# A change to a kernel

A Trainium2 kernel in raw Bass. Each change is traced through the code before it is run; then its result is given, and at the end why.

## The inputs

From the reference program:

~~~python
kernel_name = 'mk_decoder_preln_d1_seqx_r4_d37e57'
~~~

The reference program's inputs, by name, type and shape:

~~~text
x: float32 [4, 1024, 256]
ctx_1024: float32 [4, 77, 256]
L0_attn_time_decay: float32 [64]
L0_attn_time_first: float32 [64]
L0_attn_W_key: float32 [64, 256]
L0_attn_W_value: float32 [64, 256]
L0_attn_W_output: float32 [256, 64]
L0_attn_W_shift: float32 [256, 256]
L0_attn_shift_gate: float32 [256]
L0_attn_ln_w: float32 [256]
L0_attn_ln_b: float32 [256]
L0_xattn_wq: float32 [256, 256]
L0_xattn_bq: float32 [256]
L0_xattn_wk: float32 [256, 256]
L0_xattn_bk: float32 [256]
L0_xattn_wv: float32 [256, 256]
L0_xattn_bv: float32 [256]
L0_xattn_wo: float32 [256, 256]
L0_xattn_bo: float32 [256]
L0_ffn_Wg: float32 [16, 256]
L0_ffn_bg: float32 [16]
L0_ffn_Wgu: float32 [16, 256, 512]
L0_ffn_bgu: float32 [16, 512]
L0_ffn_Wd: float32 [16, 256, 256]
L0_ffn_bd: float32 [16, 256]
~~~

## The kernel

This version passes the check below. Parts that the changes do not touch are left out, as marked.

~~~python
from contextlib import ExitStack
import concourse.bass as bass
from concourse import mybir
ALU = mybir.AluOpType
ACT = mybir.ActivationFunctionType
AX = mybir.AxisListType
F32 = mybir.dt.float32
F16 = mybir.dt.float16
I32 = mybir.dt.int32
U32 = mybir.dt.uint32
ds = bass.ds
P = 128
D = 256
DC = D // P
B, T, KEYS = 4, 1024, 77
NTOK = B * T
# ... lines 17 to 19 left out
S = 64
HEADS, HD = 16, 16
HG = 8
GK = HG * KEYS
NCH = -(-GK // P)
LAST = GK - (NCH - 1) * P
GT = 4
GTOK = GT * P
GROUPS = TILES // GT
NEXP, TOPK, E = 16, 2, 256
# ... lines 30 to 58 left out
C_BQ, C_BK = _cols(DC), _cols(DC)
# ... lines 60 to 63 left out
Q_WK, Q_WV, Q_BV, Q_CTX = 0, DC * D, 2 * DC * D, 2 * DC * D + D
Q_ALL = Q_CTX + DC * B * KEYS
# ... lines 66 to 73 stand in the diff
WEX = 2 * PIECES * PW
# ... lines 75 to 81 stand in the diff
            return ctx.enter_context(nc.sbuf_tensor(name, shape, dt))
        def sem(name):
            return ctx.enter_context(nc.semaphore(name))
        X = sb("X", [P, TILES, D], F32)
# ... lines 86 to 97 stand in the diff
        ON16 = sb("ON16", [P, P], F16)
        BEX = sb("BEX", [P, F + E], F16)
# ... lines 100 to 107 left out
        AR = sb("AR", [P, 9744], F32)
        def ar(at, n, dt=F32):
            v = AR[:, at:at + n]
            return v if dt == F32 else v.bitcast(dt)
# ... lines 112 to 118 left out
        ST = ar(8704, 2 * GTOK).rearrange("p (h t) -> p h t", h=2)
        PB = ar(0, NCH * GTOK).rearrange("p (n t) -> p n t", n=NCH)
# ... lines 121 to 128 stand in the diff
        META = ar(4100, IN * 2).rearrange("p (b w) -> p b w", b=IN)
        CG = ar(1028, 2 * E).rearrange("p (b e) -> p b e", b=2)
        CT = ar(1540, 2 * E).rearrange("p (b e) -> p b e", b=2)
        CU = ar(2052, 2 * E).rearrange("p (b e) -> p b e", b=2)
        CGD = ar(2564, 2 * E).rearrange("p (b e) -> p b e", b=2)
        GH = ar(3076, E, F16).rearrange("p (b c t) -> p b c t", b=2, c=DC)
        GL = ar(3332, E, F16).rearrange("p (b c t) -> p b c t", b=2, c=DC)
# ... lines 136 to 149 left out
        Y01 = w_words[:, 0:TOPK * TILES * D].rearrange("p (i k d) -> p i k d", k=TOPK, i=TILES)
# ... lines 151 to 156 stand in the diff
        SCR = spare(7, 1)[:, F + E:]
# ... lines 158 to 161 left out
        XN = [tiles(ar(0, 16 * D)), tiles(w2[:, 0:16 * D])]
        XNT = [turned(ar(4096, 16 * D)), turned(w2[:, 16 * D:])]
        XST = [halves(ar(4096, 16 * D)), halves(w2[:, 16 * D:])]
        RS = sb("RS", [P, 2, 2, 16], F32)
        MVQ = sb("MVQ", [P, TILES, 2], F32)
        RSQ = sb("RSQ", [P, 2, TILES], F32)
        STAT3 = sb("STAT3", [P, GT, 6], F32)
# ... lines 169 to 175 stand in the diff
        I8 = sb("I8", [P, GT, 8], U32)
# ... lines 177 to 185 left out
        SC = [bank(0), bank(1)]
        MXP = bank(2, 2)
        NUM, DEN = bank(4), bank(5)
        WA, WB = bank(6), bank(7)
        WK = [WA, WB]
        MXB = MXP[:, :].rearrange("p (b n) -> p b n", b=2)
        TRA, SHA, KVA, OUA = [SC[0], SC[1]], [MXB[:, 0], MXB[:, 1]], [NUM, DEN], [WA, WB]
        LGP, UPP, ONP = MXB[:, 0, 320:384], MXB[:, 0, 384:448], MXB[:, 1, 384:448]
        MTP = [MXB[0:2 * HEADS, h, 320:448].bitcast(F16) for h in range(2)]
        GUP, GTP, YP = [MXB[:, 0], MXB[:, 1]], [NUM, DEN], [WA, WB]
# ... lines 196 to 205 stand in the diff
        names += """xq_r t_mm xqT_r q_mm qh_r ql_r mx_mm mx_r mh_s mh_r mt_mm mT_r sc_mm exp_r pv_mm rec_s at_r
            xb_r out_mm x2_r""".split()
# ... lines 208 to 213 left out
        SCT = [s["sct0"], s["sct1"]]
        RINS = [s[f"rin{i}"] for i in range(IN)]
# ... lines 216 to 222 stand in the diff
                      for h in range(2)]
# ... lines 224 to 231 left out
        def _(sp):
            def xload(q):
                sp.dma_start(X[:, 8 * q:8 * q + 8, :], x_t[:, 8 * q:8 * q + 8, :]).then_inc(XIN[q], 16)
            xload(0)
            sp.dma_start(CST[:, :], cst).then_inc(s["cst_in"], 16)
            xload(1)
            xload(2)
# ... lines 239 to 277 stand in the diff
            sp.dma_start(xs_rows[NEXP * CAP:XS_ROWS, :], PAD).then_inc(s["pads0"], 16)
            sp.wait_ge(s["pads0"], 16 * (NEXP // 2 + 1))
            sp.wait_ge(s["pads1"], 16 * (NEXP // 2))
# ... lines 281 to 309 left out
        def _(pool):
            n1 = [0]
            def c1(ins):
                n1[0] += 1
                ins.then_inc(s["consts1"], 1)
            def sel(v, op, base, pattern, cm, fill=0.0):
                pool.wait_ge(s["consts1"], n1[0])
                c1(pool.affine_select(out=v, in_=v, compare_op=op, fill=fill, base=base, pattern=pattern,
                                      channel_multiplier=cm))
# ... lines 319 to 324 left out
            def root(mv, rs, k, scale=1.0, alone=False):
# ... lines 326 to 334 left out
                return pool.tensor_scalar(rs[:, 1], rs[:, 1], -1.0, 0.0, ALU.mult, ALU.add)
# ... lines 336 to 346 stand in the diff
            c1(pool.iota(TOK[:, :], [[P, TILES]], base=0, channel_multiplier=1))
            pool.wait_ge(s["consts1"], n1[0])
# ... lines 349 to 355 left out
            pool.tensor_copy(RUN[:, 0, :], ECAP[:, :]).then_inc(s["consts_ready"], 1)
# ... lines 357 to 374 left out
            def split(n, q):
                pool.wait_ge(s["w_hi"], n + 1).then_inc(s["pool_past"], 1)
                w = W16[:, ds(n, 1), :, :].rearrange("p a v w -> p (a v) w")
                pool.tensor_tensor(w[:, 1], STG[:, q], w[:, 0], ALU.subtract).then_inc(s["w_split"], 1)
# ... lines 379 to 402 stand in the diff
                root(MVQ[:, 8 * u:8 * u + 8], RSQ[:, :, 8 * u:8 * u + 8], 8 + u).then_inc(s["rsq_r"], 1)
            def add_bo(g):
                pool.wait_ge(s["xq_r"], 4 * g + 4)
                for j in range(GT):
                    xt = X[:, ds(g * GT + j, 1), :].rearrange("p a d -> p (a d)")
                    ins = pool.tensor_tensor(xt, xt, CST[:, C_BO:C_BO + D], ALU.add)
# ... lines 409 to 418 left out
            def scatter(g, par):
                pool.wait_ge(s["lo_r"], g + 1).then_inc(s["pool_past"], 1)
                pool.wait_ge(s["slot_r"], g + 1).then_inc(s["pool_past"], 1)
                for j in range(GT):
                    for k in range(TOPK):
                        pool.indirect_dma_start(
                            xs_rows, bass.IndirectOffsetOnAxis(ap=SLOT[:, par, k, j:j + 1], axis=0),
                            RB[:, par, j, :], None, bounds_check=XS_ROWS - 1, oob_is_err=True)\
                            .then_inc(SCT[par], 16)
# ... lines 428 to 443 stand in the diff
                    kcur(b + 1, nextk)
            body(0, 0, 0, False, False, nextk=1)
# ... lines 446 to 450 left out
            body(GROUPS - 1, B - 1, 1, nxt=False)
            body(GROUPS, B, 0, attn=False)
# ... lines 453 to 459 stand in the diff
                pool.indirect_dma_start(
                    y_rows, bass.IndirectOffsetOnAxis(ap=NIX[:, k:k + 1], axis=0), CY[:, k, :], None,
                    bounds_check=TOPK * NTOK - 1, oob_is_err=False).then_inc(YSC[k], 16)
# ... lines 463 to 470 left out
        def _(act):
            act.wait_ge(s["cst_in"], 16)
            act.activation(CST[:, C_GATE:C_GATE + D], CST[:, C_GATE:C_GATE + D], ACT.Tanh, scale=0.5)\
# ... lines 474 to 481 stand in the diff
                act.wait_ge(s["w_scaled"], n + 1).then_inc(s["act_past"], 1)
                act.activation(W16[:, ds(n, 1), 0, :].rearrange("p a w -> p (a w)"), STG[:, q], ACT.Copy)\
                    .then_inc(s["w_hi"], 1)
            def norm_a(p, k, stage, n):
                src = X[:, 16 * p + k, :] if stage == 0 else XN[p][:, k, :]
                act.activation(XN[p][:, k, :], src, ACT.Identity, scale=RS[:, p, 0, n:n + 1],
                               bias=RS[:, p, 1, n:n + 1]).then_inc(s["a_nrm"], 1)
# ... lines 489 to 511 left out
            def wkv_exp(w):
                act.wait_ge(s["a_kv"], w + 1)
                if w:
                    act.wait_ge(s["a_scan"], w)
                act.activation(TW, KVA[0][:, :], ACT.Tanh, scale=0.5, bias=SMALL[:, 5:6]).then_inc(s["a_tanh"], 1)
                act.wait_ge(s["a_tanh"], w + 1)
                act.activation(TW, TW, ACT.Exp, scale=SMALL[:, 4:5], bias=SMALL[:, 4:5]).then_inc(s["a_exp"], 1)
# ... lines 519 to 528 left out
            act.wait_ge(s["kv_bias_ready"], 1)
# ... lines 530 to 539 stand in the diff
                        act.wait_ge(s["t_mm"], 2 * g).then_inc(s["act_past"], 1)
                    if not isinstance(g, int) or g >= 3:
                        act.wait_ge(s["lo_r"], g - 2).then_inc(s["act_past"], 1)
                        act.wait_ge(s["t3_mm"], 2 * (g - 2)).then_inc(s["act_past"], 1)
# ... lines 544 to 546 left out
            def evac_t(g):
                for r in range(2):
                    act.wait_ge(s["t_mm"], 2 * g + r + 1)
                    act.activation(XQT[:, :, 2 * r * P:2 * (r + 1) * P],
                                   WK[r][:, :].rearrange("p (j c t) -> p c j t", j=2, c=DC),
                                   ACT.Copy).then_inc(s["xqT_r"], 1)
# ... lines 553 to 559 stand in the diff
                for h in range(2):
# ... lines 561 to 571 stand in the diff
                for j in range(GT):
                    act.activation(X3[:, j, :], X[:, ds(g * GT + j, 1), :].rearrange("p a d -> p (a d)"),
# ... lines 574 to 591 left out
            def body(g, b, par, out=True, log=True, attn=True, nxt=True):
                first = isinstance(g, int) and g == 0
                if attn:
                    for c in range(NCH):
                        exps(g, 0, c, first)
                        if nxt and c < GT:
# ... lines 598 to 606 stand in the diff
                    for c in range(NCH):
                        exps(g, 1, c)
                if out:
                    norm_3(g - 1)
                    rows_hi(g - 1, 1 - par, b - 1 + par)
                if nxt:
                    evac_q(g + 1, 1 - par)
# ... lines 614 to 622 stand in the diff
                    evac_t3(g - 1)
            act.wait_ge(s["a_kv"], 2)
# ... lines 625 to 633 left out
            with act.Fori(1, B - 1) as b:
                body(b * 2, b, 0)
                body(b * 2 + 1, b, 1)
            body(GROUPS - 2, B - 1, 0)
# ... lines 638 to 643 stand in the diff
            def c_gh(n, q):
# ... lines 645 to 651 left out
                act.activation(CY[:, k], YP[k % 2][:, 0:D], ACT.Copy, scale=1.0 / YS).then_inc(s["cy_r"], 1)
# ... lines 653 to 658 stand in the diff
            for n in range(2, IN):
# ... lines 660 to 675 left out
        def _(pe):
            def turn_a(u, p, k):
# ... lines 678 to 680 left out
                for c in range(DC):
                    mm = pe.transpose(TRA[u % 2][:, c * P:(c + 1) * P], XN[p][:, k, c * P:(c + 1) * P], ID32[:, :])
                mm.then_inc(s["a_turn"], 1)
            def shift(p, turns):
                for n, k in enumerate(ORDER):
# ... lines 686 to 689 left out
                    for c in range(DC):
                        mm = pe.matmul(SHA[n % 2][:, 0:D], XNT[p][:, c, o * P:(o + 1) * P], cst_w(C_WSH, D, c),
# ... lines 692 to 770 left out
            def turn(src, ready, g, mm_sem):
                for r in range(2):
                    pe.wait_ge(ready, 4 * g + 2 * (r + 1))
                    for j in range(2):
                        for c in range(DC):
                            at = (j * DC + c) * P
                            mm = pe.transpose(WK[r][:, at:at + P], src[:, 2 * r + j, c * P:(c + 1) * P], ID32[:, :])
# ... lines 778 to 784 left out
            def s1_q(g):
                pe.wait_ge(s["xqT_r"], 2 * g + 2)
                for m in range(DC):
                    for c in range(DC):
                        mm = pe.matmul(WK[m][:, :], CST[:, C_WQ + c * D + m * P:C_WQ + c * D + (m + 1) * P],
                                       XQT[:, c, :], start=(c == 0), stop=(c == DC - 1))
                    mm.then_inc(s["q_mm"], 1)
            def s1_max(g, par, b, bp):
                for u in range(16):
                    j, m, half = u // 4, u // 2 % 2, u % 2
                    if u == 0:
                        pe.wait_ge(s["qh_r"], 2 * g + 2)
# ... lines 797 to 845 stand in the diff
            def s2_out(g):
                pe.wait_ge(s["at_r"], 2 * g + 2)
                if isinstance(g, int) and g == 0:
                    pe.wait_ge(s["ql_r"], 4)
                else:
                    pe.wait_ge(s["x3T_r"], 2 * g)
                for j in range(GT):
                    for c in range(DC):
                        mm = pe.matmul(WK[j // 2][:, (j % 2) * D:(j % 2 + 1) * D], AT[:, c, j * P:(j + 1) * P],
# ... lines 855 to 861 left out
            def s3_logits(g):
                pe.wait_ge(s["x3T_r"], 2 * g + 2)
                for j in range(GT):
                    for c in range(DC):
                        mm = pe.matmul(LGP[:, j * NEXP:(j + 1) * NEXP], X3T[:, c, j * P:(j + 1) * P],
                                       cst_w(C_WG, NEXP, c), start=(c == 0), stop=(c == DC - 1))
                mm.then_inc(s["lg_mm"], 1)
            def s3_prefix(g):
                pe.wait_ge(s["ms_r"], g + 1)
                ms = MS16[:, :, :].rearrange("p j e -> p (j e)")
                pe.matmul(UPP, UP16[:, :], ms, start=True, stop=True)
# ... lines 873 to 886 stand in the diff
                    s3_prefix(g - 2)
                if attn:
                    s2_pv(g, b, 0)
                if nxt:
                    s1_q(g + 1)
                if attn:
                    if log and nxt:
# ... lines 894 to 900 stand in the diff
                if out:
# ... lines 902 to 920 stand in the diff
            s3_prefix(GROUPS - 1)
            pe.wait_ge(s["c_tabe"], 19)
            pe.wait_ge(s["run_s"], 5 * GROUPS)
            pe.matmul(NUM[:, 0:P], ON16[:, :], DIAG, start=True, stop=True).then_inc(s["c_mm"], 1)
# ... lines 925 to 938 left out
            def c_gu(n, k, t, e):
# ... lines 940 to 947 left out
                for c in range(DC):
                    mm = pe.matmul(GUP[q], XTS[:, k, 2 + c], w_at(e, c * 2 * PW, F), start=False,
# ... lines 950 to 998 left out
        def _(dve):
# ... lines 1000 to 1003 left out
                dve.tensor_copy(SMALL[:, 6:7], WA[:, 401:402]).then_inc(s["kv_bias_ready"], 1)
# ... lines 1005 to 1023 left out
            def biases():
# ... lines 1025 to 1030 left out
                dve.tensor_scalar(br[:, F:F + E], br[:, F:F + E], YS / ONE, None, ALU.mult).then_inc(s["bex_s"], 1)
                dve.wait_ge(s["bex_s"], 1)
                dve.tensor_copy(bx, br).then_inc(s["bex_s"], 1)
                dve.wait_ge(s["bex_s"], 2)
                dve.tensor_tensor(br, br, bx, ALU.subtract).then_inc(s["bex_s"], 1)
# ... lines 1036 to 1038 left out
                dve.tensor_copy(mlo, MK[0:2 * NEXP, 1:2]).then_inc(s["bex_s"], 1)
                dve.wait_ge(s["bex_s"], 4)
                dve.tensor_scalar(br, br, mlo, None, ALU.mult).then_inc(s["bex_s"], 1)
# ... lines 1042 to 1059 stand in the diff
                    for k in range(8 * q, 8 * q + 8):
                        ins = dve.bn_stats(STAT[:, p, k, :], X[:, 16 * p + k, :])
# ... lines 1062 to 1126 left out
            dve.tensor_scalar(gate, gate, -0.5, 0.5, ALU.mult, ALU.add).then_inc(s["wsh_done"], 1)
            dve.wait_ge(s["etf_exp"], 2)
            dve.tensor_scalar(SMALL[:, 2:4], CST[:, C_BK:C_BK + DC], 0.25, None, ALU.mult)
            dve.tensor_scalar(SMALL[:, 4:5], SMALL[:, 1:2], -0.5, None, ALU.mult).then_inc(s["small_ready"], 1)
# ... lines 1131 to 1144 left out
            stats_q(1)
# ... lines 1146 to 1153 stand in the diff
                    dve.wait_ge(s["mx_mm"], 16 * g + (u + 1))
                    dve.tensor_reduce(MX[:, j, m * HG + 4 * half:m * HG + 4 * half + 4],
                                      MXB[:, half, 0:GK // 2].rearrange("p (h k) -> p h k", k=KEYS),
# ... lines 1157 to 1166 stand in the diff
                dve.reciprocal(AT[:, m], DEN[:, :]).then_inc(s["rec_s"], 1)
                dve.wait_ge(s["rec_s"], 2 * g + (m + 1))
                dve.tensor_tensor(AT[:, m], AT[:, m], NUM[:, :], ALU.mult).then_inc(s["at_r"], 1)
# ... lines 1170 to 1215 left out
            def s3_slots(g, par):
# ... lines 1217 to 1231 left out
                for q in range(TOPK):
                    ins = dve.tensor_tensor(MS[:, q], MS[:, q], LG[:, :, :], ALU.mult)
                ins.then_inc(s["sl_s"], 1)
                dve.wait_ge(s["sl_s"], g + 1)
# ... lines 1236 to 1242 stand in the diff
                    s2_x2(g - 1)
                    s3_stats(g - 1)
                if log:
                    s3_slots(g - 2, par)
                if attn:
                    s2_attn(g, 0)
                if nxt:
# ... lines 1250 to 1269 stand in the diff
            s3_logits(GROUPS - 1, 1, B - 1)
            s3_slots(GROUPS - 1, 1)
            dve.wait_ge(s["lo_r"], GROUPS)
            dve.wait_ge(s["pos_s"], GROUPS)
# ... lines 1274 to 1406 left out
    wexp = np.concatenate([by_part(apart(a["L0_ffn_Wgu"])), by_part(a["L0_ffn_Wd"])], 2)
    wexp = wexp.reshape(NEXP, P, PIECES, PW).transpose(0, 2, 1, 3).reshape(NPIECE, P, PW)
# ... lines 1409 to 1419 left out
~~~

## The check

Each version is built for the chip and then run in the instruction-level simulator with its race detector on. The run must end, and the outputs must be finite and agree with the reference within bounds. A version can fail by a data race, a semaphore race, a deadlock, NaN or inf, wrong values, a read of memory that it has not written, or a refusal by the build. The simulator fills memory that was never written with NaN and refuses most reads of bytes that still belong to an earlier tile.

## Change 1, to the kernel above

~~~diff
--- before.py
+++ after.py
@@ -66,8 +66,16 @@
 PW = 512
 PIECES = 3
 NPIECE = NEXP * PIECES
-A_PIECES = 2 * PIECES
-assert A_PIECES + 2 * PIECES * (NTOK // 512 - 1) == NPIECE
+A_EXP = 4
+A_PIECES = A_EXP * PIECES
+B_PIECES = A_PIECES + GROUPS * PIECES
+C_HALF = (B_PIECES + NPIECE) // 2
+PAIRS = HEADS // 2
+PK = 64
+RK = KEYS - PK
+PKW = 2 * PK + 32
+QROWS = 3 * 32 + 4
+KV_DMAS = 2 + 1 + 3 * PAIRS + 2 * GT
 A_ROOTS = 12
 assert DC * F == 2 * PW and DC * E == PW
 W_DOWN, LOW = 2 * 2 * PW, PW
@@ -75,7 +83,6 @@
 def build_decoder(nc, x, cst, kvc, wexp, bexp, out):
     xs_rows = nc.dram_tensor("xs_rows", (XS_ROWS, ROW), F32, kind="Internal").ap()
     y_rows = nc.dram_tensor("y_rows", (TOPK * NTOK, D), F32, kind="Internal").ap()
-    v_flat = nc.dram_tensor("v_flat", (B, HEADS // HG, GK, HD), F32, kind="Internal").ap()
     ctx = ExitStack()
     with ctx:
         def sb(name, shape, dt):
@@ -86,12 +93,12 @@
         W16 = sb("W16", [P, NPIECE, 2, PW], F16)
         CST = sb("CST", [P, C_ALL], F32)
         KRAW = sb("KRAW", [P, 2, DC, B, KEYS], F16)
-        KCUR = sb("KCUR", [P, 2, DC, 2, HG, KEYS], F16)
-        VFLAT = sb("VFLAT", [P, DC, NCH, HD], F32)
-        VCUR = sb("VCUR", [P, DC, NCH, 2, 2, HD], F32)
-        MV = sb("MV", [P, NCH, 2, 2, HD], F32)
+        KCUR = sb("KCUR", [P, 2, DC, HG, KEYS], F16)
+        KS = sb("KS", [P, PAIRS, B, PKW], F16)
+        DMP = sb("DMP", [P, 2, HD], F32)
+        DMR = sb("DMR", [P, GT, 2, HD], F32)
         MK = sb("MK", [P, HG], F16)
-        IND = sb("IND", [2 * HEADS, HEADS * KEYS], F16)
+        MK2 = sb("MK2", [P, 4, 2], F16)
         ID32 = sb("ID32", [P, P], F32)
         ID16 = sb("ID16", [P, P], F16)
         UP16 = sb("UP16", [P, P], F16)
@@ -121,8 +128,8 @@
         XQ = ar(2560, GT * D).rearrange("p (k d) -> p k d", k=GT)
         XQT = ar(3584, DC * GTOK).rearrange("p (c t) -> p c t", c=DC)
         X3, X3T = XQ, XQT
-        QH = ar(4608, DC * GTOK, F16).rearrange("p (b c t) -> p b c t", b=2, c=DC)
-        QL = ar(5632, DC * GTOK, F16).rearrange("p (b c t) -> p b c t", b=2, c=DC)
+        QH = ar(4608, DC * GTOK // 2, F16).rearrange("p (c t) -> p c t", c=DC)
+        QL = ar(5632, DC * GTOK // 2, F16).rearrange("p (c t) -> p c t", c=DC)
         AT = ar(6656, DC * GTOK).rearrange("p (c t) -> p c t", c=DC)
         RB = ar(7680, 2 * GT * ROW).rearrange("p (b k w) -> p b k w", b=2, k=GT)
         XTS = ar(0, IN * D, F16).rearrange("p (b v t) -> p b v t", b=IN, v=4)
@@ -151,6 +158,11 @@
         def spare(e, n):
             return w_words[:, e * WEX // 2:(e + n) * WEX // 2]
         KVC = spare(NEXP - 2, 2)
+        QS = KVC[:, 0:DC * GT * GTOK // 2].bitcast(F16).rearrange("p (m i t) -> p m i t", m=DC, i=GT)
+        VP = KVC[:, 2048:2048 + B * PAIRS * 2 * HD].rearrange("p (b n w) -> p b n w", b=B, n=PAIRS)
+        VR = CST[:, 0:B * DC * P].rearrange("p (b m w) -> p b m w", b=B, m=DC)
+        KM = spare(5, 1)[:, 0:DC * B * PKW].bitcast(F16).rearrange("p (v m b k) -> p v m b k", v=2, m=DC, b=B)
+        PAT = spare(5, 1)[:, DC * B * PKW:DC * B * PKW + PKW // 2].bitcast(F16)
         VSB = spare(6, 1)[0:KEYS, 0:B * D].rearrange("p (b e) -> p b e", b=B)
         KTMP = spare(6, 1)[:, B * D:B * D + B * KEYS]
         BRAW = spare(7, 1)
@@ -169,7 +181,7 @@
         MVA3 = sb("MVA3", [P, GT, 2], F32)
         RS3 = sb("RS3", [P, 2, GT], F32)
         MX = sb("MX", [P, GT, HEADS], F32)
-        MH = sb("MH", [P, GT, 2 * HEADS], F16)
+        MH = sb("MH", [P, GT, HEADS, 2], F16)
         MT = sb("MT", [2 * HEADS, GTOK], F16)
         LG = sb("LG", [P, GT, NEXP], F32)
         M8 = sb("M8", [P, GT, 8], F32)
@@ -196,10 +208,10 @@
         def cst_w(c0, n, c):
             return CST[:, c0 + c * n:c0 + (c + 1) * n]
         names = []
-        names += """cst_in kvc_in bex_in xin0 xin1 xin2 xin3 w_in0 w_in1 v_out v_in sct0 sct1 pads0 pads1 rin0 rin1 rin2 rin3 xts0 xts1 xts2 xts3
+        names += """cst_in kvc_in bex_in xin0 xin1 xin2 xin3 w_in kv_in qs0 qs1 sct0 sct1 pads0 pads1 rin0 rin1 rin2 rin3 xts0 xts1 xts2 xts3
             ysc0 ysc1 ysc2 ysc3 y_in0 y_in1 y_in2 y_in3 y_in4 y_in5 y_in6 y_in7 out_done""".split()
-        names += """consts1 consts_ready ind_ready small_ready gate_tanh etf_exp wsh_ready wsh_done wkv_ready
-            kv_bias_ready k_mm k_hi k_tmp k_ready kcur_r v_mm v_sb vcur_r bex_s bex_ready w_scaled w_hi
+        names += """consts1 consts_ready km_s km_r vr_z small_ready gate_tanh etf_exp wsh_ready wsh_done wkv_ready
+            kv_bias_ready k_mm k_hi k_tmp k_ready kcur_r v_mm v_sb bex_s bex_ready w_scaled w_hi
             w_split""".split()
         names += """a_stat a_aggr a_rs a_nrm a_turn a_ev a_sh a_xg a_xs a_stat2 a_aggr2 a_rs2 a_kv a_tanh a_exp
             a_wkv a_scan a_out a_x1 stq vaq rsq_r root_s""".split()
@@ -216,7 +228,7 @@
         XTIN = [s[f"xts{i}"] for i in range(IN)]
         YSC = [s[f"ysc{i}"] for i in range(IN)]
         XIN = [s[f"xin{i}"] for i in range(4)]
-        WIN = [s["w_in0"], s["w_in1"]]
+        QSIN = [s["qs0"], s["qs1"]]
         YIN = [s[f"y_in{i}"] for i in range(YCH)]
         block = ctx.enter_context(nc.Block())
         HALF_TILES = [[bb * TPB + SHIFT_TILES * h + j for bb in range(2) for j in range(SHIFT_TILES)]
@@ -239,39 +251,61 @@
             xload(3)
             sp.dma_start(KVC[:, 0:Q_ALL], kvc).then_inc(s["kvc_in"], 16)
             sp.dma_start(BRAW[0:2 * NEXP, 0:F + E], bexp).then_inc(s["bex_in"], 16)
-            def wload(e, q, h):
-                if not (isinstance(h, int) and h == 0):
-                    sp.wait_ge(WIN[q], 16 * h)
+            def wload(e):
+                if not (isinstance(e, int) and e == 0):
+                    sp.wait_ge(s["w_in"], 16 * e)
                 sp.dma_start(w_words[:, ds(e * (PIECES * PW), PIECES * PW)].rearrange("p (n w) -> p n w", w=PW),
-                             wexp[ds(e * PIECES, PIECES)].rearrange("n p w -> p n w")).then_inc(WIN[q], 16)
-            for h in range(3):
-                wload(2 * h, 0, h)
-                wload(2 * h + 1, 1, h)
+                             wexp[ds(e * PIECES, PIECES)].rearrange("n p w -> p n w")).then_inc(s["w_in"], 16)
+            for e in range(A_EXP):
+                wload(e)
+            def kv_in(dst, src):
+                sp.dma_start(dst, src).then_inc(s["kv_in"], 16)
+            sp.wait_ge(s["consts_ready"], 1)
             sp.wait_ge(s["v_sb"], B)
-            for b in range(B):
+            for i in range(2):
+                kv_in(VP[PK * i:PK * (i + 1), :, :, HD * i:HD * (i + 1)].rearrange("p b n e -> p (b n) e"),
+                      VSB[0:PK].rearrange("p b (n w) -> p (b n) w", n=PAIRS)[:, :, HD * i:HD * (i + 1)])
+            sp.wait_ge(s["km_r"], 1)
+            kv_in(KS[3 * 32:QROWS].rearrange("p n b k -> p (n b) k"),
+                  PAT[3 * 32:QROWS].unsqueeze(1).broadcast_to([QROWS - 3 * 32, PAIRS * B, PKW]))
+            for m in range(DC):
+                for i in range(GT):
+                    for t, v in enumerate((0, 1, 0)):
+                        kv_in(KS[32 * t:32 * t + 32, m * GT + i].rearrange("p b k -> p (b k)"),
+                              KM[32 * i:32 * i + 32, v, m].rearrange("p b k -> p (b k)"))
+            sp.wait_ge(s["a_kv"], 4)
+            sp.wait_ge(s["vr_z"], 1)
+            for i in range(GT):
+                for h in range(2):
+                    at, col = 32 * i + RK * h, (2 * i + h) * HD
+                    kv_in(VR[at:at + RK].rearrange("p b m w -> p (b m) w")[:, :, col:col + HD],
+                          VSB[PK:KEYS].rearrange("p b (m w) -> p (b m) w", m=DC)[:, :, col:col + HD])
+            sp.wait_ge(s["kv_in"], 16 * KV_DMAS)
+            wload(A_EXP)
+            wload(A_EXP + 1)
+            sp.wait_ge(s["vaq"], 2)
+            sp.wait_ge(s["bex_ready"], 1)
+            def q_stack(g):
                 for m in range(DC):
-                    sp.dma_start(v_flat[b, m].rearrange("(h k) e -> k h e", k=KEYS),
-                                 VSB[:, b, m * P:(m + 1) * P].rearrange("p (h e) -> p h e", h=HG))\
-                        .then_inc(s["v_out"], 16)
-            sp.wait_ge(s["v_out"], 16 * B * DC)
-            def vload(b, first=False):
-                if not first:
-                    sp.wait_ge(s["vcur_r"], b)
+                    sp.wait_ge(s["ql_r"], 2 * g + (m + 1))
+                    if not (isinstance(g, int) and g == 0):
+                        sp.wait_ge(s["sc_mm"], g * (2 * NCH) - (1 - m) * NCH)
+                    for i in range(GT):
+                        for t, q in enumerate((QH, QH, QL)):
+                            sp.dma_start(QS[32 * t:32 * t + 32, m, i], q[32 * i:32 * i + 32, m]).then_inc(QSIN[m], 16)
+                sp.wait_ge(s["mT_r"], g + 1)
                 for m in range(DC):
-                    v = v_flat[ds(b, 1), m].rearrange("a n e -> (a n) e")
-                    sp.dma_start(VFLAT[:, m, 0:NCH - 1, :],
-                                 v[0:(NCH - 1) * P, :].rearrange("(n p) e -> p n e", p=P)).then_inc(s["v_in"], 16)
-                    sp.dma_start(VFLAT[0:LAST, m, NCH - 1, :], v[(NCH - 1) * P:GK, :]).then_inc(s["v_in"], 16)
-            vload(0, True)
-            sp.wait_ge(s["a_kv"], 4)
-            sp.wait_ge(s["vaq"], 2)
-            sp.wait_ge(s["ind_ready"], 1)
-            sp.wait_ge(s["bex_ready"], 1)
-            with sp.Fori(3, NEXP // 2) as h:
-                wload(h * 2, 0, h)
-                wload(h * 2 + 1, 1, h)
-            with sp.Fori(1, B) as b:
-                vload(b)
+                    for i in range(GT):
+                        n = m * GT + i
+                        sp.dma_start(QS[3 * 32:QROWS, m, i], MT[4 * n:4 * n + 4]).then_inc(QSIN[m], 16)
+            q_stack(0)
+            wload(A_EXP + 2)
+            with sp.Fori(1, GROUPS) as g:
+                q_stack(g)
+                wload(g + (A_EXP + 2))
+            sp.wait_ge(s["pv_mm"], 2 * GROUPS)
+            for e in range(A_EXP + 2 + GROUPS, NEXP):
+                wload(e)
             sp.wait_ge(s["c_tab"], 1)
             sp.wait_ge(s["pad_r"], 2)
             pads(sp, 0)
@@ -336,11 +370,13 @@
             c1(pool.memset(MK[:, :], 1.0))
             sel(MK[:, :], ALU.is_ge, 0, [[-HD, HG]], 1)
             sel(MK[:, :], ALU.is_ge, HD - 1, [[HD, HG]], -1)
-            c1(pool.memset(MV[:, :, :, :, :].rearrange("p a b c d -> p (a b c d)"), 1.0))
-            for v in range(2):
-                pat = [[P - 2 * KEYS, NCH], [-KEYS, 2], [0, HD]]
-                sel(MV[:, :, v], ALU.is_ge, 2 * KEYS * v, pat, 1)
-                sel(MV[:, :, v], ALU.is_ge, (KEYS - 1) - 2 * KEYS * v, [[-a, n] for a, n in pat], -1)
+            c1(pool.memset(DMP[:, :, :].rearrange("p a e -> p (a e)"), 1.0))
+            sel(DMP[:, :, :], ALU.is_ge, 0, [[-PK, 2], [0, HD]], 1)
+            sel(DMP[:, :, :], ALU.is_ge, PK - 1, [[PK, 2], [0, HD]], -1)
+            c1(pool.memset(DMR[:, :, :, :].rearrange("p i a e -> p (i a e)"), 1.0))
+            sel(DMR[:, :, :, :], ALU.is_ge, 0, [[-32, GT], [-RK, 2], [0, HD]], 1)
+            sel(DMR[:, :, :, :], ALU.is_ge, RK - 1, [[32, GT], [RK, 2], [0, HD]], -1)
+            c1(pool.memset(VP[:, :, :, :].rearrange("p b n w -> p (b n w)"), 0.0))
             c1(pool.memset(ON16[:, :], 1.0))
             c1(pool.memset(UP16[:, :], 1.0))
             sel(UP16[:, :], ALU.is_gt, 0, [[1, P]], -1)
@@ -379,24 +415,42 @@
             roots_2(1)
             def kcur(b, bp):
                 if not (isinstance(b, int) and b < 2):
-                    pool.wait_ge(s["sc_mm"], (b - 1) * (4 * NCH))
+                    pool.wait_ge(s["mx_mm"], (b - 1) * 32)
                 for m in range(DC):
-                    for v in range(2):
-                        ins = pool.tensor_tensor(
-                            KCUR[:, ds(bp, 1), m, v].rearrange("p a h k -> p (a h) k"),
-                            KRAW[:, v, m, ds(b, 1), :].broadcast_to([P, HG, KEYS]),
-                            MK[:, :].unsqueeze(2).broadcast_to([P, HG, KEYS]), ALU.mult)
+                    ins = pool.tensor_tensor(
+                        KCUR[:, ds(bp, 1), m].rearrange("p a h k -> p (a h) k"),
+                        KRAW[:, 0, m, ds(b, 1), :].broadcast_to([P, HG, KEYS]),
+                        MK[:, :].unsqueeze(2).broadcast_to([P, HG, KEYS]), ALU.mult)
                 ins.then_inc(s["kcur_r"], 1)
-            ind2 = SCR[0:2 * HEADS, 0:HEADS * KEYS // 2].bitcast(F16)
-            for v, base in ((IND[:, :], 0), (ind2, KEYS * HEADS)):
-                c1(pool.memset(v, 1.0))
-                sel(v, ALU.is_ge, base, [[1, HEADS * KEYS]], -KEYS)
-                sel(v, ALU.is_ge, (KEYS - 1) - base, [[-1, HEADS * KEYS]], KEYS)
-            pool.wait_ge(s["consts1"], n1[0])
-            pool.tensor_tensor(IND[:, :], IND[:, :], ind2, ALU.add).then_inc(s["ind_ready"], 1)
+            def km(n, ins):
+                ins.then_inc(s["km_s"], 1)
+                pool.wait_ge(s["km_s"], n)
+            km(1, pool.tensor_tensor(MK2[:, 0:2], MK[:, 0:4].rearrange("p (i a) -> p i a", a=2),
+                                     MK[:, 4:8].rearrange("p (i a) -> p i a", a=2), ALU.add))
+            km(2, pool.tensor_tensor(MK2[:, 2], MK2[:, 0], MK2[:, 1], ALU.add))
+            km(3, pool.memset(PAT, 1.0))
+            km(4, pool.memset(PAT[:, 2 * KEYS:PKW], 0.0))
+            for at, n in ((0, PK), (2 * PK, RK)):
+                pool.affine_select(out=PAT[:, at:at + n], in_=PAT[:, at:at + n], compare_op=ALU.is_ge, fill=0.0,
+                                   base=97, pattern=[[0, n]], channel_multiplier=-1)
+                pool.affine_select(out=PAT[:, at + n:at + 2 * n], in_=PAT[:, at + n:at + 2 * n],
+                                   compare_op=ALU.is_ge, fill=0.0, base=-98, pattern=[[0, n]], channel_multiplier=1)
+            km(5, pool.memset(KM[:, :, :, :, 2 * KEYS:PKW].rearrange("p v m b k -> p (v m b) k"), 0.0))
             pool.wait_ge(s["k_ready"], DC)
             kcur(0, 0)
-            for n in range(A_PIECES):
+            for v in range(2):
+                for m in range(DC):
+                    for at, k0, n in ((0, 0, PK), (2 * PK, PK, RK)):
+                        ins = pool.tensor_tensor(
+                            KM[:, v, m, :, at:at + 2 * n].rearrange("p b (a k) -> p b a k", a=2),
+                            KRAW[:, v, m, :, k0:k0 + n].unsqueeze(2).broadcast_to([P, B, 2, n]),
+                            MK2[:, 2].unsqueeze(1).unsqueeze(3).broadcast_to([P, B, 2, n]), ALU.mult)
+            ins.then_inc(s["km_r"], 1)
+            for n in range(A_PIECES // 2):
+                split(n, n % 2)
+            pool.wait_ge(s["a_kv"], 4)
+            pool.memset(CST[:, 0:B * DC * P], 0.0).then_inc(s["vr_z"], 1)
+            for n in range(A_PIECES // 2, A_PIECES):
                 split(n, n % 2)
             for u in range(4):
                 pool.wait_ge(s["vaq"], u // 2 + 1)
@@ -428,16 +482,15 @@
             def body(g, b, par, out=True, log=True, attn=True, nxt=True, nextk=None):
                 if attn:
                     add_bo(g)
-                if attn and nxt:
-                    for k in range(PIECES):
-                        split(g * (2 * PIECES) + (A_PIECES + k), k % 2)
+                if attn:
+                    for k in range(2):
+                        split(g * PIECES + (A_PIECES + k), (par + k) % 2)
                 if out:
                     root3(g - 1)
                 if log:
                     scatter(g - 2, par)
-                if attn and nxt:
-                    for k in range(PIECES, 2 * PIECES):
-                        split(g * (2 * PIECES) + (A_PIECES + k), k % 2)
+                if attn:
+                    split(g * PIECES + (A_PIECES + 2), par)
                 if out:
                     low_rows(g - 1, 1 - par)
                 if nextk is not None:
@@ -453,7 +506,11 @@
             pool.memset(PAD, 0.0).then_inc(s["pad_r"], 1)
             pool.wait_ge(s["pad_r"], 1)
             pool.memset(PAD[:, D:D + 1], float(FAR)).then_inc(s["pad_r"], 1)
+            for n in range(B_PIECES, C_HALF):
+                split(n, n % 2)
             scatter(GROUPS - 1, 1)
+            for n in range(C_HALF, NPIECE):
+                split(n, n % 2)
             def y_scatter(n, k):
                 pool.wait_ge(s["nix_r"], n + 1).then_inc(s["pool_past"], 1)
                 pool.wait_ge(s["cy_r"], n + 1).then_inc(s["pool_past"], 1)
@@ -474,8 +531,8 @@
                 .then_inc(s["gate_tanh"], 1)
             act.activation(SMALL[:, 0:1], CST[:, C_TD:C_TD + 1], ACT.Exp).then_inc(s["etf_exp"], 1)
             act.activation(SMALL[:, 1:2], CST[:, C_TF:C_TF + 1], ACT.Exp).then_inc(s["etf_exp"], 1)
-            def whi(n, q, e_sem, loaded):
-                act.wait_ge(e_sem, loaded).then_inc(s["act_past"], 1)
+            def whi(n, q, loaded):
+                act.wait_ge(s["w_in"], loaded).then_inc(s["act_past"], 1)
                 if not (isinstance(n, int) and n < 2):
                     act.wait_ge(s["w_split"], n - 1).then_inc(s["act_past"], 1)
                 act.activation(STG[:, q], w_words[:, ds(n * PW, PW)], ACT.Copy, scale=WSC).then_inc(s["w_scaled"], 1)
@@ -530,10 +587,12 @@
             wkv_exp(0)
             stage_2(1, 1)
             wkv_exp(1)
-            wkv_exp(2)
-            for n in range(A_PIECES):
-                whi(n, n % 2, WIN[n // PIECES], 16)
-            wkv_exp(3)
+            for w in range(2, 4):
+                for n in range(3 * w - 6, 3 * w - 3):
+                    whi(n, n % 2, 16 * (n // PIECES + 1))
+                wkv_exp(w)
+            for n in range(6, A_PIECES):
+                whi(n, n % 2, 16 * (n // PIECES + 1))
             def norm_q(g, j, first=False):
                 if j == 0:
                     if not first:
@@ -553,7 +612,7 @@
             def evac_q(g, par):
                 for m in range(DC):
                     act.wait_ge(s["q_mm"], 2 * g + m + 1)
-                    act.activation(QH[:, par, m], WK[m][:, :], ACT.Identity, bias=CST[:, C_BQ + m:C_BQ + m + 1])\
+                    act.activation(QH[:, m], WK[m][:, :], ACT.Identity, bias=CST[:, C_BQ + m:C_BQ + m + 1])\
                         .then_inc(s["qh_r"], 1)
             def evac_m(g):
                 act.wait_ge(s["mt_mm"], g + 1)
@@ -561,11 +620,10 @@
                     ins = act.activation(MT[:, h * 2 * P:(h + 1) * 2 * P], MTP[h], ACT.Copy)
                 ins.then_inc(s["mT_r"], 1)
             def exps(g, m, c, first=False):
-                rows = P if c < NCH - 1 else LAST
                 act.wait_ge(s["sc_mm"], g * (2 * NCH) + (m * NCH + c + 1))
                 if c == 0 and not first:
                     act.wait_ge(s["pv_mm"], 2 * g + m)
-                act.activation(PB[0:rows, c, :], SC[(m * NCH + c) % 2][0:rows, :], ACT.Exp)\
+                act.activation(PB[:, c, :], SC[(m * NCH + c) % 2][:, :], ACT.Exp)\
                     .then_inc(s["exp_r"], 1)
             def norm_3(g):
                 act.wait_ge(s["rs3_r"], g + 1)
@@ -598,9 +656,9 @@
                             norm_q(g + 1, c)
                 if log:
                     pair_exp(g - 2)
-                if attn and nxt:
-                    for k in range(PIECES):
-                        whi(g * (2 * PIECES) + (A_PIECES + k), k % 2, WIN[0], g * 16 + 32)
+                if attn:
+                    for k in range(2):
+                        whi(g * PIECES + (A_PIECES + k), (par + k) % 2, g * 16 + 16 * (A_EXP + 1))
                 if nxt:
                     evac_t(g + 1)
                 if attn and not nxt:
@@ -614,9 +672,8 @@
                 if attn and nxt:
                     for c in range(NCH):
                         exps(g, 1, c)
-                        if c >= NCH - PIECES:
-                            k = c + 2 * PIECES - NCH
-                            whi(g * (2 * PIECES) + (A_PIECES + k), k % 2, WIN[1], g * 16 + 32)
+                if attn:
+                    whi(g * PIECES + (A_PIECES + 2), par, g * 16 + 16 * (A_EXP + 1))
                 if nxt:
                     evac_m(g + 1)
                 if out:
@@ -638,6 +695,8 @@
             body(GROUPS - 1, B - 1, 1, nxt=False)
             body(GROUPS, B, 0, attn=False, nxt=False)
             pair_exp(GROUPS - 1)
+            for n in range(B_PIECES, C_HALF):
+                whi(n, n % 2, 16 * (n // PIECES + 1))
             def c_tanh(n, q):
                 act.wait_ge(s["cg_r"], n + 1)
                 act.activation(CT[:, q], CG[:, q], ACT.Tanh, scale=ALPHA / 2).then_inc(s["ctanh_r"], 1)
@@ -653,6 +712,8 @@
             act.wait_ge(s["c_tab"], 1)
             act.wait_ge(s["pad_r"], 2)
             pads(act, 1)
+            for n in range(C_HALF, NPIECE):
+                whi(n, n % 2, 16 * (n // PIECES + 1))
             c_tanh(0, 0)
             c_tanh(1, 1)
             c_gh(0, 0)
@@ -797,49 +858,46 @@
                         pe.wait_ge(s["kcur_r"], b + 1)
                     if not (isinstance(g, int) and g == 0 and u < 2):
                         pe.wait_ge(s["mx_r"], 16 * g + (u - 1))
-                    pe.matmul(MXB[:, half, 0:GK // 2], QH[:, par, m, j * P:(j + 1) * P],
-                              KCUR[:, ds(bp, 1), m, 0, 4 * half:4 * half + 4].rearrange("p a h k -> p (a h k)"),
+                    pe.matmul(MXB[:, half, 0:GK // 2], QH[:, m, j * P:(j + 1) * P],
+                              KCUR[:, bp, m, 4 * half:4 * half + 4].rearrange("p h k -> p (h k)"),
                               start=True, stop=True).then_inc(s["mx_mm"], 1)
                     yield
             def s1_mt(g):
                 pe.wait_ge(s["mh_r"], g + 1)
                 for j in range(GT):
-                    mm = pe.transpose(MTP[j // 2][:, j % 2 * P:(j % 2 + 1) * P], MH[:, j, :], ID16[:, :])
+                    mm = pe.transpose(MTP[j // 2][:, j % 2 * P:(j % 2 + 1) * P], MH[:, j].rearrange("p h v -> p (h v)"),
+                                      ID16[:, :])
                 mm.then_inc(s["mt_mm"], 1)
-            def s2_scores(g, par, bp, m, c, units=iter(())):
-                if m == 0 and c == 0:
-                    pe.wait_ge(s["mT_r"], g + 1)
-                    pe.wait_ge(s["ql_r"], 2 * g + 2)
-                rows = P if c < NCH - 1 else LAST
-                if not (isinstance(g, int) and g == 0 and m == 0 and c < 2):
+            def s2_scores(g, b, m, c):
+                if c == 0:
+                    pe.wait_ge(QSIN[m], (3 * GT + GT) * 16 * (g + 1))
+                    if g == 0:
+                        pe.wait_ge(s["kv_in"], 16 * KV_DMAS)
+                if not (g == 0 and m == 0 and c < 2):
                     pe.wait_ge(s["exp_r"], g * (2 * NCH) + (m * NCH + c - 1))
-                o = SC[(m * NCH + c) % 2][0:rows, :]
-                kk = KCUR[:, ds(bp, 1), m].rearrange("p a v h k -> p (a v) (h k)")
-                kh, kl = kk[:, 0, c * P:c * P + rows], kk[:, 1, c * P:c * P + rows]
-                ind = IND[:, m * GK + c * P:m * GK + c * P + rows]
-                pe.matmul(o, ind, MT[:, :], start=True, stop=False)
-                next(units, None)
-                pe.matmul(o, kh, QL[:, par, m], start=False, stop=False)
-                next(units, None)
-                pe.matmul(o, kl, QH[:, par, m], start=False, stop=False)
-                next(units, None)
-                pe.matmul(o, kh, QH[:, par, m], start=False, stop=True).then_inc(s["sc_mm"], 1)
-                next(units, None)
+                o = SC[(m * NCH + c) % 2]
+                if c < GT:
+                    mm = pe.matmul(o[:, :], KS[0:QROWS, m * GT + c, b, 0:P], QS[0:QROWS, m, c], start=True, stop=True)
+                else:
+                    for i in range(GT):
+                        mm = pe.matmul(o[32 * i:32 * i + 32, :], KS[0:QROWS, m * GT + i, b, P:PKW],
+                                       QS[0:QROWS, m, i], start=True, stop=True)
+                mm.then_inc(s["sc_mm"], 1)
             def s2_pv(g, b, m, units=iter(())):
                 pe.wait_ge(s["exp_r"], g * (2 * NCH) + (m + 1) * NCH)
-                if m == 0:
-                    pe.wait_ge(s["vcur_r"], b + 1)
-                if not (isinstance(g, int) and g == 0 and m == 0):
+                if not (g == 0 and m == 0):
                     pe.wait_ge(s["at_r"], 2 * g + m)
-                for o, w in ((NUM, VCUR[:, m]), (DEN, MV)):
-                    for v in range(2):
-                        for j in range(4):
-                            rows = P if j + v < NCH - 1 else LAST
-                            mm = pe.matmul(o[32 * j:32 * j + 32, :],
-                                           w[0:rows, j + v, v].rearrange("p a e -> p (a e)"),
-                                           PB[0:rows, j + v, :], start=(v == 0), stop=(v == 1))
-                        if (o, v) != (DEN, 1):
-                            next(units, None)
+                dmp, dmr = DMP[:, :, :].rearrange("p a e -> p (a e)"), DMR[:, :, :, :].rearrange("p i a e -> p i (a e)")
+                for o, whole, rest in ((NUM, VP[:, b, m * GT:(m + 1) * GT], VR[:, b, m]), (DEN, None, None)):
+                    for j in range(GT):
+                        w = dmp if whole is None else whole[:, j]
+                        mm = pe.matmul(o[32 * j:32 * j + 32, :], w, PB[:, j, :], start=True, stop=False)
+                    next(units, None)
+                    for j in range(GT):
+                        w = dmr[:, j] if rest is None else rest[:, 32 * j:32 * j + 32]
+                        mm = pe.matmul(o[32 * j:32 * j + 32, :], w, PB[:, NCH - 1, :], start=False, stop=True)
+                    if o is NUM:
+                        next(units, None)
                 mm.then_inc(s["pv_mm"], 1)
                 for _ in units:
                     pass
@@ -873,14 +931,19 @@
                 pe.matmul(ONP, ON16[:, :], ms, start=True, stop=True).then_inc(s["px_mm"], 1)
             def body(g, b, par, bp, b1, bp1, out=True, log=True, attn=True, nxt=True):
                 if attn:
-                    for c in range(NCH):
-                        s2_scores(g, par, bp, 0, c)
+                    s2_scores(g, b, 0, 0)
+                    s2_scores(g, b, 0, 1)
                 if log:
                     if not nxt:
                         pe.wait_ge(s["run_s"], 5 * (g - 2))
                     s3_logits(g - 2)
+                if attn:
+                    s2_scores(g, b, 0, 2)
+                    s2_scores(g, b, 0, 3)
                 if out:
                     s2_out(g - 1)
+                if attn:
+                    s2_scores(g, b, 0, 4)
                 if nxt:
                     s1_turn(g + 1)
                 if log:
@@ -894,7 +957,9 @@
                         pe.wait_ge(s["run_s"], 5 * (g - 1))
                     units = s1_max(g + 1, 1 - par, b1, bp1) if nxt else iter(())
                     for c in range(NCH):
-                        s2_scores(g, par, bp, 1, c, units if c >= 1 else iter(()))
+                        s2_scores(g, b, 1, c)
+                        for _ in range(2 if c else 1):
+                            next(units, None)
                     s2_pv(g, b, 1, units)
                 if nxt:
                     s1_mt(g + 1)
@@ -902,19 +967,14 @@
                     s3_turn(g - 1, nxt)
             pe.wait_ge(s["a_x1"], 16)
             pe.wait_ge(s["consts_ready"], 1)
-            pe.wait_ge(s["ind_ready"], 1)
             s1_turn(0)
             s1_q(0)
             for _ in s1_max(0, 0, 0, 0):
                 pass
             s1_mt(0)
-            body(0, 0, 0, 0, 0, 0, False, False)
-            body(1, 0, 1, 0, 1, 1, log=False)
-            with pe.Fori(1, B - 1) as b:
-                body(b * 2, b, 0, b % 2, b, b % 2)
-                body(b * 2 + 1, b, 1, b % 2, b + 1, (b + 1) % 2)
-            body(GROUPS - 2, B - 1, 0, 1, B - 1, 1)
-            body(GROUPS - 1, B - 1, 1, 1, None, None, nxt=False)
+            for g in range(GROUPS):
+                n = (g + 1) // 2
+                body(g, g // 2, g % 2, g // 2 % 2, n, n % 2, out=g >= 1, log=g >= 2, nxt=g + 1 < GROUPS)
             body(GROUPS, None, 0, None, None, None, attn=False, nxt=False)
             pe.wait_ge(s["run_s"], 5 * (GROUPS - 1))
             s3_logits(GROUPS - 1)
@@ -1042,18 +1102,6 @@
                 dve.wait_ge(s["bex_s"], 5)
                 dve.scalar_tensor_tensor(out=bx, in0=bx, scalar=mhi, in1=br, op0=ALU.mult,
                                          op1=ALU.add).then_inc(s["bex_ready"], 1)
-            def vcur(b):
-                dve.wait_ge(s["v_in"], (b + 1) * (32 * DC))
-                for m in range(DC):
-                    for n in range(2):
-                        rows, c0, c1 = (P, 0, NCH - 1) if n == 0 else (LAST, NCH - 1, NCH)
-                        vf = VFLAT[0:rows, m, c0:c1, :]
-                        nn = c1 - c0
-                        ins = dve.tensor_tensor(
-                            VCUR[0:rows, m, c0:c1].rearrange("p n v a e -> p n (v a) e"),
-                            vf.unsqueeze(2).broadcast_to([rows, nn, 4, HD]),
-                            MV[0:rows, c0:c1].rearrange("p n v a e -> p n (v a) e"), ALU.mult)
-                ins.then_inc(s["vcur_r"], 1)
             def stats_1(p):
                 for q in range(2):
                     dve.wait_ge(XIN[2 * p + q], 16)
@@ -1146,8 +1194,8 @@
             def s1_ql(g, par):
                 for m in range(DC):
                     dve.wait_ge(s["qh_r"], 2 * g + m + 1)
-                    dve.scalar_tensor_tensor(out=QL[:, par, m], in0=WK[m][:, :], scalar=CST[:, C_BQ + m:C_BQ + m + 1],
-                                             in1=QH[:, par, m], op0=ALU.add, op1=ALU.subtract).then_inc(s["ql_r"], 1)
+                    dve.scalar_tensor_tensor(out=QL[:, m], in0=WK[m][:, :], scalar=CST[:, C_BQ + m:C_BQ + m + 1],
+                                             in1=QH[:, m], op0=ALU.add, op1=ALU.subtract).then_inc(s["ql_r"], 1)
             def s1_max(g):
                 for u in range(16):
                     j, m, half = u // 4, u // 2 % 2, u % 2
@@ -1157,10 +1205,10 @@
                                       AX.X, ALU.max).then_inc(s["mx_r"], 1)
             def s1_mh(g):
                 dve.wait_ge(s["mx_r"], 16 * g + 16)
-                dve.tensor_scalar(MH[:, :, 0:HEADS], MX[:, :, :], -1.0, None, ALU.mult).then_inc(s["mh_s"], 1)
+                dve.tensor_scalar(MH[:, :, :, 0], MX[:, :, :], -1.0, None, ALU.mult).then_inc(s["mh_s"], 1)
                 dve.wait_ge(s["mh_s"], g + 1)
-                dve.scalar_tensor_tensor(out=MH[:, :, HEADS:2 * HEADS], in0=MX[:, :, :], scalar=-1.0,
-                                         in1=MH[:, :, 0:HEADS], op0=ALU.mult, op1=ALU.subtract)\
+                dve.scalar_tensor_tensor(out=MH[:, :, :, 1], in0=MX[:, :, :], scalar=-1.0,
+                                         in1=MH[:, :, :, 0], op0=ALU.mult, op1=ALU.subtract)\
                     .then_inc(s["mh_r"], 1)
             def s2_attn(g, m):
                 dve.wait_ge(s["pv_mm"], 2 * g + (m + 1))
@@ -1236,7 +1284,7 @@
                 dve.tensor_reduce(SLF[:, :, :], MS[:, :, :, :], AX.X, ALU.add).then_inc(s["slf_s"], 1)
                 dve.wait_ge(s["slf_s"], g + 1)
                 dve.tensor_copy(SLOT[:, par], SLF[:, :, :]).then_inc(s["slot_r"], 1)
-            def body(g, b, par, b1=None, out=True, log=True, attn=True, nxt=True):
+            def body(g, b, par, out=True, log=True, attn=True, nxt=True):
                 if log:
                     s3_logits(g - 2, par, b - 1)
                 if out:
@@ -1250,20 +1298,16 @@
                     s1_ql(g + 1, 1 - par)
                     s1_max(g + 1)
                     s1_mh(g + 1)
-                if b1 is not None:
-                    dve.wait_ge(s["pv_mm"], 2 * g + 2)
-                    vcur(b1)
                 if attn:
                     s2_attn(g, 1)
-            vcur(0)
             s1_ql(0, 0)
             s1_max(0)
             s1_mh(0)
             body(0, 0, 0, out=False, log=False)
-            body(1, 0, 1, 1, log=False)
+            body(1, 0, 1, log=False)
             with dve.Fori(1, B - 1) as b:
                 body(b * 2, b, 0)
-                body(b * 2 + 1, b, 1, b + 1)
+                body(b * 2 + 1, b, 1)
             body(GROUPS - 2, B - 1, 0)
             body(GROUPS - 1, B - 1, 1, nxt=False)
             body(GROUPS, B, 0, attn=False, nxt=False)
~~~

### Trace

1. Hunks in order.
   - Constants: `A_EXP`, `PAIRS`, `PK`=64, `RK`=13, `PKW`=160, `QROWS`=100, `KV_DMAS`; `v_flat` goes.
   - Buffers: `KCUR` loses its low half; `VFLAT`, `VCUR`, `MV`, `IND` go; `KS`, `DMP`, `DMR`, `MK2` come; `QH` and `QL` lose their `par` dimension.
   - Views: `QS`, `VP` in experts 14 and 15; `VR` in `CST`; `KM`, `PAT` in expert 5; `MH` interleaves its halves.
   - Semaphores: `w_in`, `kv_in`, `qs0`, `qs1`, `km_s`, `km_r`, `vr_z` come.
   - SP: new loads and `q_stack`. Pool: masks, `KM`, respaced `split`. ACT: `whi`, `evac_q`, `exps`.
   - PE: `s2_scores`, `s2_pv`, body unrolled. DVE: `vcur` goes; `QL` and `MH` reindexed.

2. Spaces. `KM` takes 1280 words and `PAT` 80, inside the 1536 words of expert 5. `QS` takes words 0..2047 of `KVC` and `VP` 2048..3071, exactly two experts. `wload(A_EXP + 1)` (expert 5) follows `sp.wait_ge(s["kv_in"], 16 * KV_DMAS)`; expert 6, which holds `VSB`, follows `q_stack(0)`; 14 and 15 follow `pv_mm` at 16. The line that defines `w2` and the `CST` columns under `VR` are left out, so neither is judged.

3. Does the `kv_in` count match? Issued: 2 for `VP`, 1 for `PAT`, 2·4·3=24 for `KS`, 4·2=8 for `VR`: 35. `KV_DMAS` is 2+1+24+8=35, and only the total is waited. This closes.

4. Are the score operands right? `MT` rows are (head, high/low), so pair n owns rows 4n..4n+3, copied to `QS` rows 96..99. `PAT` keeps rows up to 97 for the first head's columns and from 98 for the second's. `KS` blocks hold high, low, high key parts against `QH`, `QH`, `QL`, the same three products. Columns 154..159 are zeroed in `KM` by `km(5, ...)` and in `PAT` by `km(4, ...)`. Hence `exps` over 128 rows sees score 0 there, exp gives 1, and `DMR` and `VR` hold zeros in those rows. All 100 rows read have a writer.

5. PV. The whole chunks use `start=True` into quadrant j, the rest chunks `start=False` into the same quadrant. By the Trainium skill's PSUM page a `first_mm` clears only its bank and its written quadrants, so the four groups do not disturb one another. `VR` rows 32j+13h carry columns of head 2j+h only. Closed.

6. Weights. `whi` in group g takes pieces 12+3g..14+3g, expert 4+g, and waits 16g+80, five experts at g=0 and twelve at g=7. STG slot: n%2=(g+k)%2 equals `(par + k) % 2`. Pieces 36..41 and 42..47 follow with the same parity on ACT and Pool. Does `wload(6)` come in time? It follows `q_stack(0)`, while ACT needs expert 6 only at g=2. Each load waits for the previous one's full count, so `w_in` is exact.

7. `QS` reuse. `q_stack(g)` for m=0 waits `sc_mm` at 10g-5, for m=1 at 10g: for g=1 that is 5 and 10, for g=7 it is 65 and 70. Those are the last reads of group g-1 for each m. PE waits `QSIN[m]` at 256(g+1), 12+4 copies each, and the next group's copies cannot start before that wait has passed. No semaphore race and no `QS` overwrite.

8. `MT` reuse. `evac_m(g+1)` follows `exps(g, 1, c)` on ACT, which needs `sc_mm` of m=1, which needs `QSIN[1]` complete, and the m=0 `MT` copies were covered by `QSIN[0]`. PE's old wait on `mT_r` is inherited too: SP waits `mT_r` before the `MT` copies. Closed.

9. `KCUR` reuse: `kcur(b)` waits `mx_mm` at 32(b-1), the two groups of batch b-2. Only `s1_max` reads `KCUR` now. Closed.

10. `QH` and `QL` now have one buffer. Is every reader of group g finished before group g+1 is written? Readers of `QH[:, m]` are `s1_max(g)`, `s1_ql(g)` and the copies `sp.dma_start(QS[32 * t:32 * t + 32, m, i], q[32 * i:32 * i + 32, m])`. The writer is ACT's `act.activation(QH[:, m], WK[m][:, :], ...)` in `evac_q(g + 1)`, whose only wait is `q_mm` at 2(g+1)+m+1.

11. m=0, g=0. ACT runs `exps(0, 0, c)` before `evac_q(1)`; each waits `sc_mm`, and PE's `s2_scores(0, 0, 0, 0)` waited `QSIN[0]` at 256, all sixteen copies of m=0. So `QH[:, 0]` is safe.

12. m=1, g=0. PE's body order is the five m=0 scores, `s1_turn(1)`, `s2_pv(0, 0, 0)`, `s1_q(1)`, and only then `s2_scores(0, 0, 1, 0)`, the first place that waits `QSIN[1]`. `q_mm` is raised by `s1_q(1)`, before it. On ACT, `evac_q(1)` stands before the `exps(g, 1, c)` loop when `nxt` is true. So the write of `QH[:, 1]` for group 1 has no chain from completion of the eight DMAs that read `QH[:, 1]` for group 0. `s1_ql(1)` then overwrites `QL[:, 1]` after `qh_r`, with the four `QL[:, 1]` reads equally unwaited.

13. Might the later `MT` copies on the same queue supply the order, since `QSIN[0]` includes four issued after the m=1 copies? The DMA page states that completion is not FIFO per issuing engine. Its weaker promise, that earlier reads are finished, holds only within one queue of one SDMA engine. A copy of 32 partitions spreads over 16 engines; an `MT` copy of 4 rows over at most 4. The reads on the other engines remain uncovered. Another route: the `w_in` waits of ACT at g need expert 4+g, which SP issued before `q_stack(g)`; they order nothing. SP itself never waits `QSIN[1]`. A middle trip, g=3, has the same order: `q_mm` at 10 comes from `s1_q(4)`, ahead of the `QSIN[1]` wait at 1024. At g=7 `nxt` is false and no overwrite by `evac_q` or `s1_ql` follows.

14. Weighing. Counts, masks, sizes and slots close. The single-buffered `QH[:, 1]` and `QL[:, 1]` are read by SP's DMAs and rewritten by ACT and DVE with no semaphore between, already in group 0. No wait cycle was found that would stop the run earlier. The values may well come out right in time, as the copies start long before, but the accesses are unordered and the race detector is on. The forecast is a data race.

Verdict before the run: it fails with a data race (chance of passing: 25 in 100).

### Result

The version failed with a data race.

~~~text
RaceCondition: Single-core race (core 0)
WRITE(AR) without proper synchronization with prior op READ(AR) that updates qs1 to 32, but this WRITE only waited on qs1 >= 0. The prior op is SDMA packets on HWDGE queue of SP (qSPDynamicHW) engines 0,1,2,3,4,5,6,7,8,9,10,11,12,13,14,15 (#61 on engine 0).
Prior Instruction I-128 :  SP DMACopy out=[dt.float16@W16_set+1617920:[[49152, 32], [1, 512]]] in=[dt.float16@AR_set+9728:[[19488, 32], [1, 512]]] queue=qSPDynamicHW mode=Copy oob_is_err=True cce_op=AluOpType.bypass single_packet=False ant_dge_precooked=False  update:S[qs1]+=16
Current Instruction I-1886 : ACT Activation wait:S[q_mm]>=4 out=[dt.float16@AR_set+9728:[[19488, 128], [1, 512]]] in=[dt.float32@bank7_set:[[512, 128], [1, 512]], dt.float32@CST_set+2311:[[2618, 128], [1, 1]], 1, 0] func=ActivationFunctionType.Identity  update:S[qh_r]++1
~~~

## Trying a fix

Step 12 found this: `q_mm` 4 is `evac_q(1)` at m=1, AR offset 9728 is `QH[:, 1]`, and `qs1` 32 is that m's second copy. The write needs the prior group's full `QSIN[m]`. Waiting in `evac_q` also covers `QL`, through `qh_r`.

~~~diff
--- before.py
+++ after.py
@@ -612,4 +612,6 @@
             def evac_q(g, par):
                 for m in range(DC):
+                    if not (isinstance(g, int) and g == 0):
+                        act.wait_ge(QSIN[m], g * ((3 * GT + GT) * 16))
                     act.wait_ge(s["q_mm"], 2 * g + m + 1)
                     act.activation(QH[:, m], WK[m][:, :], ACT.Identity, bias=CST[:, C_BQ + m:C_BQ + m + 1])\
~~~

The wait asks for 256 per finished group, twelve query copies and four `MT` copies. Those copies need only `ql_r`, `sc_mm` and `mT_r` counts reached before `evac_q(g + 1)`, so no cycle appears. The next increments follow `ql_r`, hence follow this wait. `QL` is ordered through `qh_r`. The remaining risk is a second fault that the race hid, most likely in the `CST` columns under `VR` or the `w2` area, whose left-out lines cannot be checked. Chance of passing: 80 in 100.

The patched version passed the check.

The run confirms that the patch closes the race and brings no deadlock or later fault; the patched version was not run on a chip. It cures the fault and keeps the single buffers, giving up the overlap of the m=1 write in `evac_q(g + 1)` with group g's m=1 copies, `MT` rows included. For m=0 the wait adds no order, since `exps(g, 0, c)` already stands behind `QSIN[0]`. The forecast's "need only `ql_r`, `sc_mm` and `mT_r` counts" is too narrow: SP's earlier waits, such as `w_in` in `wload`, stand before them too.

## Why change 1 failed

Before the change `QH[:, par, m]` and `QL[:, par, m]` alternated buffers and no printed DMA read them; PE and DVE, the readers, were ordered by their own semaphores. The deciding rule comes from the Trainium skill's page on DMA: only the full completion count shows that a transfer is done. A chip is thus exposed as well: a late copy would take group 1's values. Whether one is late there is not run.

The trace in hindsight. The forecast before the first run was right. Step 12 decided it, and it names the m=1 write of group 1, as the message does. Step 13 holds too in refusing the later `MT` copies as cover: 32 rows spread over 16 engines, which the message's list 0 to 15 confirms, against at most 4 for 4 rows.

Step 2 left the `w2` and `CST` layouts open because their lines are left out; the patched version keeps both layouts, and it passed. The second race named in step 12, on `QL[:, 1]`, is not in the message; the patched version lacks it, since `s1_ql` waits for `qh_r`, raised only after the new wait.

To carry over. When a change makes DMAs the readers of a buffer that is written again, and above all when it also removes the double buffering, check that the next writer is ordered after the full completion count of those DMAs, by its own wait or through another engine's, for each half separately. A half covered through a later consumer, as m=0 is here, says nothing about the other.
